# Resetting the logits accumulator between groups: a ScalarE write of a blank tile in place of the repeated TensorE bit-clearing matmuls, with the semaphores rearranged to match

A Trainium2 kernel in raw Bass, reviewed for correctness before it was run.

## The reference

~~~python
import numpy as np
import jax
import jax.numpy as jnp
def _softmax(x, axis=-1):
    return jax.nn.softmax(x, axis=axis)
def _gelu(x):
    return jax.nn.gelu(x, approximate=True)
def _silu(x):
    return jax.nn.silu(x)
def _sigmoid(x):
    return jax.nn.sigmoid(x)
def _layernorm(x, axis=-1, eps=1e-05):
    m = jnp.mean(x, axis=axis, keepdims=True)
    v = jnp.var(x, axis=axis, keepdims=True)
    return (x - m) / jnp.sqrt(v + eps)
def _scatter_add(tgt, idx, src, axis=0):
    return tgt.at[idx].add(src)
def _segment_sum(src, seg, n):
    return jax.ops.segment_sum(src, seg, n)
kernel_name = 'mk_rec_standalone_d1_rec_r8_b4fa67'
def setup_inputs(seed: int=0):
    np.random.seed(seed)
    _w = jnp.asarray
    def _rec_inputs():
        import jax
        import jax.numpy as jnp
        _rk = jax.random.key(seed)
        r_x = -9.29491e-05 + 1.00016 * jax.random.normal(jax.random.fold_in(_rk, 1), (2048, 39, 64), jnp.float32)
        return r_x
    r_x = _rec_inputs()
    def _L0_rec_setup():
        import jax, jax.numpy as jnp
        import numpy as np
        key = jax.random.key(seed)
        ks = jax.random.split(key, 4)
        B, F, D, A = (256, 39, 64, 64)
        x = jax.random.normal(ks[0], (B, F, D), dtype=jnp.float32)
        W_w = jax.random.normal(ks[1], (D, A), dtype=jnp.float32) * (1.0 / np.sqrt(D))
        b_w = jnp.zeros((A,), dtype=jnp.float32)
        W_h = jax.random.normal(ks[2], (A,), dtype=jnp.float32) * (1.0 / np.sqrt(A))
        b_h = jnp.zeros((1,), dtype=jnp.float32)
        W_p = jax.random.normal(ks[3], (D, 1), dtype=jnp.float32) * (1.0 / np.sqrt(D))
        b_p = jnp.zeros((1,), dtype=jnp.float32)
        return {'x': x, 'W_w': W_w, 'b_w': b_w, 'W_h': W_h, 'b_h': b_h, 'W_p': W_p, 'b_p': b_p}
    _L0_rec_all = _L0_rec_setup()
    _L0_rec_in = {k: v for k, v in _L0_rec_all.items() if k in ('W_w', 'b_w', 'W_h', 'b_h', 'W_p', 'b_p')}
    del _L0_rec_all
    return {'r_x': r_x, 'L0_rec_W_w': _L0_rec_in['W_w'], 'L0_rec_b_w': _L0_rec_in['b_w'], 'L0_rec_W_h': _L0_rec_in['W_h'], 'L0_rec_b_h': _L0_rec_in['b_h'], 'L0_rec_W_p': _L0_rec_in['W_p'], 'L0_rec_b_p': _L0_rec_in['b_p']}
def reference(r_x, L0_rec_W_w, L0_rec_b_w, L0_rec_W_h, L0_rec_b_h, L0_rec_W_p, L0_rec_b_p):
    import jax
    import jax.numpy as jnp
    def _L0_rec_ref(x, W_w, b_w, W_h, b_h, W_p, b_p):
        import jax, jax.numpy as jnp
        import numpy as np
        B, F, D = x.shape
        row, col = np.triu_indices(F, k=1)
        ip = x[:, row, :] * x[:, col, :]
        hidden = jax.nn.relu(jnp.einsum('bpd,da->bpa', ip, W_w) + b_w)
        logits = jnp.einsum('bpa,a->bp', hidden, W_h) + b_h[0]
        a = jax.nn.softmax(logits, axis=1)[:, :, None]
        pooled = jnp.sum(a * ip, axis=1)
        return pooled @ W_p + b_p
    y = _L0_rec_ref(r_x, L0_rec_W_w, L0_rec_b_w, L0_rec_W_h, L0_rec_b_h, L0_rec_W_p, L0_rec_b_p)
    return y
_drawn_inputs = setup_inputs
def setup_inputs(seed=0):
    import zlib
    import numpy as np
    out = dict(_drawn_inputs(seed))
    spreads = {'L0_rec_b_w': (0.0, 0.1)}
    factors = {}
    for name, (base, spread) in spreads.items():
        noise = np.random.default_rng([zlib.crc32(name.encode()), seed]).standard_normal(out[name].shape)
        drawn = base * np.exp(spread * noise) if base else spread * noise
        out[name] = jnp.asarray(drawn.astype(out[name].dtype))
    for name, factor in factors.items():
        out[name] = (out[name] * factor).astype(out[name].dtype)
    return out
~~~

## The kernel before

This version passed the check below.

~~~python
import concourse.bass as bass
from concourse import mybir
from contextlib import ExitStack
def bass_pairwise_attention_pooling(
    nc: bass.Bass,
    x: bass.AP,
    w_hidden: bass.AP,
    b_hidden: bass.AP,
    w_logit: bass.AP,
    b_logit: bass.AP,
    w_out: bass.AP,
    b_out: bass.AP,
    y: bass.AP,
):
    fp32 = mybir.dt.float32
    ALU = mybir.AluOpType
    ACT = mybir.ActivationFunctionType
    AX = mybir.AxisListType
    BATCHES, FIELDS, D = x.shape
    A = w_hidden.shape[1]
    P = 2 * D
    assert P == 128 and A == D and FIELDS % 2 == 1
    HALF = BATCHES // 2
    OFFSETS = FIELDS // 2
    PAIRS = FIELDS * OFFSETS
    WIDE = FIELDS + OFFSETS
    QUADS = 4
    STEPS = HALF // QUADS
    GROUP_STEPS = P // 2 // QUADS
    GROUPS = STEPS // GROUP_STEPS
    BLOCK_STEPS = 4
    BLOCKS = STEPS // BLOCK_STEPS
    GROUP_BLOCKS = GROUP_STEPS // BLOCK_STEPS
    ROW_DUOS = BLOCK_STEPS * QUADS // 2
    BLOCK_DUOS = 2 * ROW_DUOS
    ROWS = D + FIELDS
    TILE = 32
    LINE = 2 * TILE
    assert D == 2 * TILE and FIELDS >= TILE and WIDE <= LINE
    FIRST_FIELD = FIELDS - TILE
    PIECES = ((FIRST_FIELD, TILE), (0, FIRST_FIELD))
    assert GROUP_BLOCKS == 4
    BANK = 512
    HCOLS = (PAIRS + 1) // 2
    THIRDS = 3
    CHUNKS = THIRDS * BLOCK_STEPS
    ITEMS = CHUNKS + 1
    CROSS_AT = 2
    CHUNK = 2 * PAIRS // THIRDS
    XCOLS = ROW_DUOS * FIELDS
    LOWEST = -3.0e38
    assert XCOLS <= BANK and CHUNK <= BANK and CHUNK * THIRDS == 2 * PAIRS
    SLOTS = (1, 0, 1, 0, 2, 0, 1, 2, 0, 1, 0, 2)
    GRAM_SLOT = 2
    HELD = 7
    def place(item):
        return CROSS_AT if item == "gram" else item + (item >= CROSS_AT)
    def slot_of(item):
        return GRAM_SLOT if item == "gram" else SLOTS[item]
    def reads_before(item, v):
        others = [place(other) for other in (*range(CHUNKS), "gram") if slot_of(other) == slot_of(item)]
        same = [at for at in others if at < place(item)]
        if same:
            return ITEMS * v + max(same) + 1
        if isinstance(v, int) and v == 0:
            return None
        return ITEMS * (v - 1) + max(others) + 1
    FIRST_X = ((0, slice(0, ROW_DUOS), 2), (0, slice(ROW_DUOS, 2 * ROW_DUOS), 0), (1, slice(0, 2 * ROW_DUOS), 2))
    first_x_dram = x.rearrange("(v u b) f d -> u f v b d", v=BLOCKS, u=2)
    x_rows_dram = x.rearrange("(v p h) f (e d) -> h e f v p d", v=BLOCKS, h=2, e=2)
    gram = nc.dram_tensor("gram", [BATCHES, FIELDS, WIDE], fp32, kind="Internal").ap()
    gram_blocks = gram.rearrange("(v u p h) i w -> h u i v p w", h=2, v=BLOCKS, u=2)
    gram_rows = gram.rearrange("(t q h) i w -> h q t (i w)", h=2, q=QUADS)
    y_rows_dram = y.rearrange("(g c) o -> g (c o)", g=GROUPS)
    ctx = ExitStack()
    with ctx:
        def sb(name, shape, dt=fp32):
            return ctx.enter_context(nc.sbuf_tensor(name, shape, dt))
        def ps(name, shape):
            return ctx.enter_context(nc.psum_tensor(name, shape, fp32))
        def sem(name):
            return ctx.enter_context(nc.semaphore(name))
        w_tiles = sb("w_tiles", [P, P])
        b_col = sb("b_col", [P, 1])
        wp_col = sb("wp_col", [P, 1])
        bh_col = sb("bh_col", [P, 1])
        bp_col = sb("bp_col", [P, 1])
        head_cols = sb("head_cols", [P, 2, TILE + GROUP_STEPS - 1])
        head_w = sb("head_w", [P, BLOCK_STEPS, 2, TILE])
        ident = sb("ident", [P, P])
        first_x_rows = sb("first_x_rows", [ROWS, 2 * ROW_DUOS, D])
        x_rows = sb("x_rows", [P, BLOCK_DUOS, 2, TILE])
        x_wide = sb("x_wide", [P, BLOCK_DUOS, LINE])
        x_scaled = sb("x_scaled", [P, BLOCK_DUOS, FIELDS])
        prod = sb("prod", [P, BLOCK_STEPS, QUADS * PAIRS])
        hidden = sb("hidden", [P, BLOCK_STEPS, 2, 2 * PAIRS])
        gram_out = sb("gram_out", [P, 2, 2, ROW_DUOS, WIDE])
        values = sb("values", [P, 2 * HCOLS])
        neg_max = sb("neg_max", [P, 1])
        exp_bias = sb("exp_bias", [P, 1])
        logits_copy = sb("logits_copy", [P, 2, HCOLS])
        exps = sb("exps", [P, 2, HCOLS])
        weighted = sb("weighted", [P, 2 * HCOLS])
        exp_sum = sb("exp_sum", [P, 1])
        pooled = sb("pooled", [P, 1])
        inv_sum = sb("inv_sum", [P, 1])
        y_all = sb("y_all", [P, GROUPS])
        y_rows = sb("y_rows", [GROUPS, P])
        z = ps("z", [P, 3, 2, BANK])
        logits = ps("logits", [P, 2, BANK])
        zeroed = sem("zeroed")
        x_rows_zeroed = sem("x_rows_zeroed")
        z_cleared = sem("z_cleared")
        w_loaded = sem("w_loaded")
        head_cols_loaded = sem("head_cols_loaded")
        b_col_loaded = sem("b_col_loaded")
        wp_col_loaded = sem("wp_col_loaded")
        scalars_loaded = sem("scalars_loaded")
        head_w_ready = sem("head_w_ready")
        ident_ready = sem("ident_ready")
        first_x_loaded = [sem(f"first_x_loaded{i}") for i in range(3)]
        x_loaded = sem("x_loaded")
        x_cols_ready = sem("x_cols_ready")
        x_turned = sem("x_turned")
        x_spread = sem("x_spread")
        act_spread = sem("act_spread")
        x_scaled_ready = sem("x_scaled_ready")
        gram_wrapped = sem("gram_wrapped")
        gram_written = [sem(f"gram_written{i}") for i in range(2)]
        values_loaded = sem("values_loaded")
        first_prod_ready = sem("first_prod_ready")
        prod_ready = sem("prod_ready")
        z_claimed = sem("z_claimed")
        z_ready = sem("z_ready")
        z_read = sem("z_read")
        half_done = sem("half_done")
        logits_done = sem("logits_done")
        logits_opened = sem("logits_opened")
        max_ready = sem("max_ready")
        bias_ready = sem("bias_ready")
        logits_free = sem("logits_free")
        exps_ready = sem("exps_ready")
        pooled_ready = sem("pooled_ready")
        inv_ready = sem("inv_ready")
        y_ready = sem("y_ready")
        y_turned = sem("y_turned")
        y_rows_ready = sem("y_rows_ready")
        y_stored = sem("y_stored")
        N_SCALARS = 2
        GRAM_DMAS = 4
        VALUE_DMAS = 2 * QUADS
        block = ctx.enter_context(nc.Block())
        @block.sync
        def _(sp):
            def load(v):
                if isinstance(v, int) and v == 1:
                    sp.wait_ge(x_rows_zeroed, 1)
                else:
                    sp.wait_ge(x_spread, v + 1)
                for h in range(2):
                    for e in range(2):
                        for j, (first, rows) in enumerate(PIECES):
                            at = h * D + e * TILE
                            sp.dma_start(x_rows[at:at + rows, :, j, :],
                                         x_rows_dram[h, e, first:first + rows, bass.ds(v, 1), :, :]
                                         ).then_inc(x_loaded, 16)
            def write_gram(v, slot):
                sp.wait_ge(gram_wrapped, v + 1)
                for u in range(2):
                    for h in range(2):
                        at = (h ^ u) * D
                        sp.dma_start(gram_blocks[h, u, :, bass.ds(v, 1), :, :],
                                     gram_out[at:at + FIELDS, slot, u, :, :]).then_inc(gram_written[slot], 16)
            def load_values(g):
                if not (isinstance(g, int) and g == 0):
                    sp.wait_ge(pooled_ready, g)
                for written in gram_written:
                    sp.wait_ge(written, 16 * GRAM_DMAS * (GROUP_BLOCKS // 2) * (g + 1))
                for q in range(QUADS):
                    for h in range(2):
                        at = 32 * q + GROUP_STEPS * h
                        first = gram_rows[h, q, bass.ds(GROUP_STEPS * g, GROUP_STEPS), 1:2]
                        bands = bass.AP(first.tensor, first.offset,
                                        [first.ap[0], [WIDE + 1, FIELDS], [1, OFFSETS]])
                        sp.dma_start(values[at:at + GROUP_STEPS, 0:PAIRS].rearrange(
                            "p (i k) -> p i k", k=OFFSETS), bands).then_inc(values_loaded, 16)
            for i, (u, batches, _) in enumerate(FIRST_X):
                sp.dma_start(first_x_rows[u * D:u * D + FIELDS, batches, :],
                             first_x_dram[u, :, 0, batches, :]).then_inc(first_x_loaded[i], 16)
            for h in range(2):
                sp.dma_start(b_col[h * D:(h + 1) * D, :],
                             b_hidden.rearrange("(a o) -> a o", o=1)).then_inc(b_col_loaded, 16)
            for h in range(2):
                sp.dma_start(wp_col[h * D:(h + 1) * D, :], w_out).then_inc(wp_col_loaded, 16)
            sp.wait_ge(zeroed, 1)
            for h in range(2):
                for b in range(2):
                    at = GROUP_STEPS - 1 + GROUP_STEPS * (h ^ b)
                    sp.dma_start(head_cols[h * D:(h + 1) * D, b, at:at + 1],
                                 w_logit.rearrange("(a o) -> a o", o=1)).then_inc(head_cols_loaded, 16)
            for col, scalar in ((bh_col, b_logit), (bp_col, b_out)):
                sp.dma_start(col[:, :],
                             scalar.rearrange("(a o) -> a o", o=1).broadcast_to((P, 1))).then_inc(scalars_loaded, 16)
            load(1)
            def group(g, last=False):
                for m in range(GROUP_BLOCKS):
                    v = GROUP_BLOCKS * g + m
                    write_gram(v, m % 2)
                    if not (last and m >= GROUP_BLOCKS - 2):
                        load(v + 2)
                load_values(g)
            group(0)
            with sp.Fori(1, GROUPS - 1) as g:
                group(g)
            group(GROUPS - 1, last=True)
            sp.wait_ge(y_rows_ready, 1)
            sp.dma_start(y_rows_dram, y_rows[:, :]).then_inc(y_stored, 16)
            sp.wait_ge(y_stored, 16)
        @block.gpsimd
        def _(pool):
            nc.gpsimd.memset(ident[:, :], 0.0).then_inc(ident_ready, 1)
            pool.wait_ge(ident_ready, 1)
            nc.gpsimd.affine_select(out=ident[:, :], in_=ident[:, :], compare_op=ALU.not_equal, fill=1.0, base=0,
                                    pattern=[[-1, P]], channel_multiplier=1).then_inc(ident_ready, 1)
            def place_heads(step):
                pool.wait_ge(logits_done, step - BLOCK_STEPS + 1)
                at = GROUP_STEPS - 1 - step % GROUP_STEPS
                nc.gpsimd.tensor_copy(head_w[:, step % BLOCK_STEPS, :, :],
                                      head_cols[:, :, at:at + TILE]).then_inc(head_w_ready, 1)
            def wrap_gram(v):
                pool.wait_ge(z_read, ITEMS * v + place("gram") + 1)
                rows = gram_out[0:ROWS, v % 2, :, :, :].rearrange("p u d w -> p (u d) w")
                nc.gpsimd.tensor_copy(rows[:, :, FIELDS:WIDE], rows[:, :, 0:OFFSETS]).then_inc(gram_wrapped, 1)
            pool.wait_ge(head_cols_loaded, 16 * 4)
            for step in range(BLOCK_STEPS):
                at = GROUP_STEPS - 1 - step
                nc.gpsimd.tensor_copy(head_w[:, step, :, :], head_cols[:, :, at:at + TILE]).then_inc(head_w_ready, 1)
            wrap_gram(0)
            for step in range(BLOCK_STEPS, STEPS):
                if step % BLOCK_STEPS == BLOCK_STEPS - 1:
                    wrap_gram(step // BLOCK_STEPS)
                place_heads(step)
        @block.vector
        def _(dve):
            nc.vector.memset(head_cols[:, :, :], 0.0).then_inc(zeroed, 1)
            nc.vector.memset(z[TILE:D, GRAM_SLOT, 0, QUADS * FIELDS:XCOLS], 0.0).then_inc(z_cleared, 1)
            nc.vector.memset(x_rows[:, :, 1, :], 0.0).then_inc(x_rows_zeroed, 1)
            nc.vector.memset(values[:, PAIRS:2 * HCOLS], 0.0)
            nc.vector.memset(logits[:, 1, PAIRS - HCOLS:HCOLS], LOWEST).then_inc(logits_free, 1)
            def spread(v):
                dve.wait_ge(x_loaded, 16 * 4 * len(PIECES) * v)
                dve.wait_ge(prod_ready, BLOCK_STEPS * v)
                dve.wait_ge(z_ready, ITEMS * (v - 1) + place("gram") + 1)
                nc.vector.transpose(x_wide[:, :, :].rearrange("p q f -> p (q f)"),
                                    x_rows[:, :, :, :].rearrange("p q j d -> p (q j d)")).then_inc(x_turned, 1)
                dve.wait_ge(x_turned, v)
                nc.vector.tensor_copy(x_wide[:, :, FIELDS:WIDE], x_wide[:, :, 0:OFFSETS]).then_inc(x_spread, 1)
                nc.vector.tensor_scalar(x_scaled[:, :, :], x_wide[:, :, 0:FIELDS], wp_col[:, 0:1], None,
                                        ALU.mult).then_inc(x_scaled_ready, 1)
            def spread_first():
                dve.wait_ge(x_cols_ready, 1)
                cols = z[:, FIRST_X[0][2], 0, 0:QUADS * FIELDS].rearrange("p (q f) -> p q f", f=FIELDS)
                nc.vector.tensor_copy(x_wide[:, 0:QUADS, 0:FIELDS], cols).then_inc(x_spread, 1)
                nc.vector.tensor_copy(x_wide[:, 0:QUADS, FIELDS:WIDE], cols[:, :, 0:OFFSETS]).then_inc(x_spread, 1)
            def multiply(v, i, duos=slice(0, QUADS), ready=prod_ready):
                first, stride, count = QUADS * i + duos.start, duos.step or 1, len(range(QUADS)[duos])
                x0 = x_wide[:, first:first + 1, 0:FIELDS]
                one = bass.AP(x0.tensor, x0.offset, [x0.ap[0], [stride * LINE, count], [1, FIELDS], [0, OFFSETS]])
                x1 = x_wide[:, first:first + 1, 1:1 + FIELDS]
                other = bass.AP(x1.tensor, x1.offset, [x1.ap[0], [stride * LINE, count], [1, FIELDS], [1, OFFSETS]])
                p0 = prod[:, i, PAIRS * duos.start:PAIRS * duos.start + 1]
                out = bass.AP(p0.tensor, p0.offset, [p0.ap[0], [stride * PAIRS, count], [OFFSETS, FIELDS], [1, OFFSETS]])
                if i == 0:
                    dve.wait_ge(x_spread, v + 2)
                if not (isinstance(v, int) and v == 0):
                    dve.wait_ge(z_ready, ITEMS * (v - 1) + place(THIRDS * i + THIRDS - 1) + 1)
                elif i in (1, 2):
                    dve.wait_ge(act_spread, 2 * i)
                nc.vector.tensor_tensor(out, one, other, ALU.mult).then_inc(ready, 1)
            def find_max(g):
                if isinstance(g, int) and g == GROUPS - 1:
                    dve.wait_ge(logits_done, GROUP_STEPS * (g + 1))
                    found = logits[:, :, 0:HCOLS]
                else:
                    dve.wait_ge(logits_free, g + 2)
                    found = logits_copy[:, :, :]
                nc.vector.tensor_reduce(neg_max[:, :], found, AX.XY, ALU.max, negate=True).then_inc(max_ready, 1)
                dve.wait_ge(max_ready, g + 1)
                nc.vector.tensor_scalar(exp_bias[:, :], neg_max[:, :], bh_col[:, 0:1], bh_col[:, 0:1],
                                        ALU.subtract, ALU.add).then_inc(bias_ready, 1)
            def pool_group(g):
                dve.wait_ge(exps_ready, g + 1)
                dve.wait_ge(values_loaded, 16 * VALUE_DMAS * (g + 1))
                nc.vector.tensor_tensor_reduce(out=weighted[:, :], in0=exps[:, :, :].rearrange("p b n -> p (b n)"),
                                               in1=values[:, :], scale=1.0, scalar=0.0,
                                               op0=ALU.mult, op1=ALU.add, accum_out=pooled[:, :]).then_inc(pooled_ready, 1)
                nc.vector.reciprocal(inv_sum[:, :], exp_sum[:, :]).then_inc(inv_ready, 1)
                dve.wait_ge(pooled_ready, g + 1)
                dve.wait_ge(inv_ready, g + 1)
                nc.vector.tensor_scalar(y_all[:, bass.ds(g, 1)], pooled[:, :], inv_sum[:, 0:1], bp_col[:, 0:1],
                                        ALU.mult, ALU.add).then_inc(y_ready, 1)
            def block_work(v, to_max=None, to_pool=None, more=True):
                multiply(v, 0)
                if to_max is not None:
                    find_max(to_max)
                multiply(v, 1)
                multiply(v, 2)
                if to_pool is not None:
                    pool_group(to_pool)
                multiply(v, 3)
                if more:
                    spread(v + 1)
            def group(g):
                block_work(GROUP_BLOCKS * g + 1, to_max=g - 1)
                block_work(GROUP_BLOCKS * g + 2, to_pool=g - 1)
                block_work(GROUP_BLOCKS * g + 3)
                block_work(GROUP_BLOCKS * g + 4)
            spread_first()
            multiply(0, 0, slice(0, QUADS, 2), first_prod_ready)
            multiply(0, 0, slice(1, QUADS, 2))
            for i in range(1, BLOCK_STEPS):
                multiply(0, i)
            dve.wait_ge(wp_col_loaded, 16 * 2)
            spread(1)
            dve.wait_ge(scalars_loaded, 16 * N_SCALARS)
            for v in range(1, GROUP_BLOCKS + 1):
                block_work(v)
            with dve.Fori(1, GROUPS - 1) as g:
                group(g)
            block_work(BLOCKS - 3, to_max=GROUPS - 2)
            block_work(BLOCKS - 2, to_pool=GROUPS - 2)
            block_work(BLOCKS - 1, more=False)
            find_max(GROUPS - 1)
            pool_group(GROUPS - 1)
            dve.wait_ge(y_turned, 1)
            nc.vector.tensor_copy(y_rows[:, :].rearrange("g (t e) -> g t e", t=GROUP_STEPS),
                                  z[0:GROUPS, 0, 0, 0:P].rearrange("g (e t) -> g t e", t=GROUP_STEPS)
                                  ).then_inc(y_rows_ready, 1)
        @block.scalar
        def _(act):
            def spread_rest():
                for i, (u, batches, slot) in enumerate(FIRST_X[1:]):
                    first, end = batches.start // 2, batches.stop // 2
                    act.wait_ge(x_cols_ready, i + 2)
                    cols = z[:, slot, u, first * FIELDS:end * FIELDS].rearrange("p (q f) -> p q f", f=FIELDS)
                    wide = x_wide[:, ROW_DUOS * u + first:ROW_DUOS * u + end, :]
                    nc.scalar.copy(wide[:, :, 0:FIELDS], cols).then_inc(act_spread, 1)
                    nc.scalar.copy(wide[:, :, FIELDS:WIDE], cols[:, :, 0:OFFSETS]).then_inc(act_spread, 1)
            def rectify(v, j):
                i, k = j // THIRDS, j % THIRDS
                if k == 0 and not (isinstance(v, int) and v == 0):
                    act.wait_ge(logits_done, BLOCK_STEPS * (v - 1) + i + 1)
                act.wait_ge(z_ready, ITEMS * v + place(j) + 1)
                nc.scalar.activation(hidden[:, i, :, CHUNK * k:CHUNK * (k + 1)], z[:, slot_of(j), :, 0:CHUNK],
                                     ACT.Relu, bias=b_col[:, 0:1]).then_inc(z_read, 1)
            def copy_gram(v, slot, writes):
                act.wait_ge(z_ready, ITEMS * v + place("gram") + 1)
                if not (isinstance(writes, int) and writes == 0):
                    act.wait_ge(gram_written[slot], 16 * GRAM_DMAS * writes)
                nc.scalar.copy(gram_out[0:ROWS, slot, :, :, 0:FIELDS],
                               z[0:ROWS, GRAM_SLOT, :, 0:XCOLS].rearrange("p u (d f) -> p u d f", f=FIELDS)
                               ).then_inc(z_read, 1)
            def copy_logits(g):
                act.wait_ge(logits_opened, g + 2)
                if not (isinstance(g, int) and g == 0):
                    act.wait_ge(exps_ready, g)
                nc.scalar.copy(logits_copy[:, :, :], logits[:, :, 0:HCOLS]).then_inc(logits_free, 1)
            def exponentials(g, taken):
                act.wait_ge(bias_ready, g + 1)
                if not (isinstance(g, int) and g == 0):
                    act.wait_ge(pooled_ready, g)
                    act.wait_ge(inv_ready, g)
                nc.scalar.activation(exps[:, :, :], taken, ACT.Exp, bias=exp_bias[:, 0:1],
                                     accum_out=exp_sum[:, :]).then_inc(exps_ready, 1)
            def block_work(v, slot, writes, to_copy=None, to_exp=None):
                for j in range(CHUNKS):
                    rectify(v, j)
                    if j == CROSS_AT - 1:
                        copy_gram(v, slot, writes)
                    if j == 4 and to_copy is not None:
                        copy_logits(to_copy)
                    if j == 9 and to_exp is not None:
                        exponentials(to_exp, logits_copy[:, :, :])
            for h in range(2):
                for c in range(2):
                    act.dma_start(w_tiles[h * D:(h + 1) * D, c * A:(c + 1) * A], w_hidden).then_inc(w_loaded, 16)
            spread_rest()
            act.wait_ge(x_spread, 2)
            act.wait_ge(act_spread, 4)
            act.wait_ge(wp_col_loaded, 16 * 2)
            nc.scalar.mul(x_scaled[:, :, :], x_wide[:, :, 0:FIELDS], wp_col[:, 0:1]).then_inc(x_scaled_ready, 1)
            act.wait_ge(b_col_loaded, 16 * 2)
            block_work(0, 0, 0)
            block_work(1, 1, 0)
            block_work(2, 0, 1)
            block_work(3, 1, 1)
            with act.Fori(1, GROUPS - 1) as g:
                for m in range(GROUP_BLOCKS):
                    block_work(GROUP_BLOCKS * g + m, m % 2, GROUP_BLOCKS // 2 * g + m // 2,
                               to_copy=g - 1 if m == 0 else None, to_exp=g - 1 if m == 1 else None)
            for m in range(GROUP_BLOCKS):
                v = BLOCKS - GROUP_BLOCKS + m
                block_work(v, m % 2, v // 2, to_copy=GROUPS - 2 if m == 0 else None,
                           to_exp=GROUPS - 2 if m == 1 else None)
            exponentials(GROUPS - 1, logits[:, :, 0:HCOLS])
        @block.tensor
        def _(pe):
            def transpose(slot, u, duos):
                rows = slice(u * D, u * D + FIELDS)
                for d in duos:
                    duo = first_x_rows[rows, 2 * d:2 * d + 2, :].rearrange("f h d -> f (h d)")
                    last = nc.tensor.matmul(z[:, slot, u, FIELDS * d:FIELDS * (d + 1)], duo, ident[rows, rows],
                                            is_transpose=True, start=True, stop=True, tile_position=(u * D, 0))
                last.then_inc(x_cols_ready, 1)
            def gram_matrices(v):
                for d in range(ROW_DUOS):
                    for u in range(2):
                        for h in range(2):
                            row, col, duo = h * D, (h ^ u) * D, u * ROW_DUOS + d
                            last = nc.tensor.matmul(z[col:col + FIELDS, GRAM_SLOT, u, FIELDS * d:FIELDS * (d + 1)],
                                                    x_scaled[row:row + D, duo, :], x_wide[row:row + D, duo, 0:FIELDS],
                                                    start=True, stop=True, tile_position=(row, col))
                last.then_inc(z_ready, 1)
            def chunk(v, j):
                i, k = j // THIRDS, j % THIRDS
                for a in range(0, A, TILE):
                    for b in range(2):
                        for h in range(2):
                            row, col, first = h * D, (h ^ b) * A + a, 2 * PAIRS * b + CHUNK * k
                            last = nc.tensor.matmul(z[col:col + TILE, slot_of(j), b, 0:CHUNK],
                                                    w_tiles[row:row + D, col:col + TILE],
                                                    prod[row:row + D, i, first:first + CHUNK],
                                                    start=True, stop=True, tile_position=(row, col))
                last.then_inc(z_ready, 1)
            def hidden_layer(v, j):
                i, k = j // THIRDS, j % THIRDS
                if isinstance(v, int) and v == 0 and i == 0:
                    pe.wait_ge(first_prod_ready if k == 0 else prod_ready, 1)
                elif k == 0:
                    pe.wait_ge(prod_ready, BLOCK_STEPS * v + i + 1)
                before = reads_before(j, v)
                if before is not None:
                    pe.wait_ge(z_read, before)
                elif j == 1:
                    pe.wait_ge(act_spread, 2)
                nc.tensor.sem_inc(z_claimed, 1)
                chunk(v, j)
            def cross_work(v):
                j = CROSS_AT
                pe.wait_ge(x_scaled_ready, v + 1)
                if j % THIRDS == 0:
                    pe.wait_ge(prod_ready, BLOCK_STEPS * v + j // THIRDS + 1)
                if isinstance(v, int) and v == 0:
                    pe.wait_ge(x_spread, 2)
                    pe.wait_ge(act_spread, 4)
                else:
                    pe.wait_ge(z_read, reads_before("gram", v))
                pe.wait_ge(z_read, reads_before(j, v))
                nc.tensor.sem_inc(z_claimed, 1)
                gram_matrices(v)
                chunk(v, j)
            def open_logits():
                for b in range(2):
                    for q in range(QUADS):
                        last = nc.tensor.matmul(logits[TILE * q:TILE * (q + 1), b, HCOLS + 1:HCOLS + 3],
                                                w_tiles[b * D:(b + 1) * D, 0:TILE], w_tiles[b * D:(b + 1) * D, 0:2],
                                                start=True, stop=True, skip_group_check=True,
                                                tile_position=(b * D, TILE * q))
                last.then_inc(logits_opened, 1)
            def logit_half(e, half):
                for q in range(QUADS):
                    for c in range(2):
                        part, row, b = half ^ c, c * A, q // 2
                        first, cols = q % 2 * PAIRS + part * HCOLS, HCOLS - part
                        last = nc.tensor.matmul(logits[TILE * q:TILE * (q + 1), part, 0:cols],
                                                head_w[row:row + A, e, b, :],
                                                hidden[row:row + A, e, b, first:first + cols],
                                                start=False, stop=True, skip_group_check=True,
                                                tile_position=(row, TILE * q))
                return last
            def first_half(v, i):
                pe.wait_ge(head_w_ready, BLOCK_STEPS * v + i + 1)
                pe.wait_ge(z_read, ITEMS * v + place(THIRDS * i + THIRDS - 1) + 1)
                nc.tensor.sem_inc(z_claimed, 1)
                logit_half(i, i % 2).then_inc(half_done, 1)
            def second_half(v, i):
                pe.wait_ge(half_done, BLOCK_STEPS * v + i + 1)
                nc.tensor.sem_inc(z_claimed, 1)
                logit_half(i, 1 - i % 2).then_inc(logits_done, 1)
            def block_work(v, following=True):
                def chunks(*js):
                    for j in js:
                        if j >= HELD:
                            hidden_layer(v, j)
                        elif following:
                            hidden_layer(v + 1, j)
                chunks(7)
                pe.wait_ge(logits_free, v // GROUP_BLOCKS + 1)
                first_half(v, 0)
                chunks(8)
                second_half(v, 0)
                chunks(9)
                first_half(v, 1)
                chunks(10, 11)
                second_half(v, 1)
                chunks(0)
                first_half(v, 2)
                chunks(1)
                second_half(v, 2)
                if following:
                    cross_work(v + 1)
                chunks(3)
                first_half(v, 3)
                chunks(4)
                second_half(v, 3)
                if following:
                    with pe.If(v % GROUP_BLOCKS == GROUP_BLOCKS - 1):
                        open_logits()
                chunks(5, 6)
            pe.wait_ge(ident_ready, 2)
            pe.wait_ge(z_cleared, 1)
            for i, (u, batches, slot) in enumerate(FIRST_X):
                pe.wait_ge(first_x_loaded[i], 16)
                transpose(slot, u, range(batches.start // 2, batches.stop // 2))
            pe.wait_ge(w_loaded, 16 * 4)
            for j in range(CROSS_AT):
                hidden_layer(0, j)
            cross_work(0)
            pe.wait_ge(logits_free, 1)
            nc.tensor.sem_inc(z_claimed, 1)
            open_logits()
            for j in range(CROSS_AT + 1, HELD):
                hidden_layer(0, j)
            with pe.Fori(0, BLOCKS - 1) as v:
                block_work(v)
            block_work(BLOCKS - 1, following=False)
            pe.wait_ge(y_ready, GROUPS)
            nc.tensor.matmul(z[0:GROUPS, 0, 0, 0:P], y_all[:, :], ident[:, :],
                             is_transpose=True, start=True, stop=True).then_inc(y_turned, 1)
_INS = ['r_x', 'L0_rec_W_w', 'L0_rec_b_w', 'L0_rec_W_h', 'L0_rec_b_h', 'L0_rec_W_p', 'L0_rec_b_p']
_OUTS = [((2048, 1), 'float32')]
def kernel(**inputs):
    import numpy as _np
    import concourse.bacc as _bacc
    from concourse import mybir as _mybir
    from concourse.bass_utils import run_bass_kernel_spmd as _run
    nc = _bacc.Bacc("TRN2", target_bir_lowering=False, num_devices=1)
    arrays, args = {}, []
    for name in _INS:
        a = _np.ascontiguousarray(inputs[name])
        arrays[f"in_{name}_dram"] = a
        args.append(nc.dram_tensor(f"in_{name}_dram", a.shape, _mybir.dt.from_np(a.dtype), kind="ExternalInput").ap())
    for i, (shape, dtype) in enumerate(_OUTS):
        dt = _mybir.dt.from_np(_np.dtype(dtype))
        args.append(nc.dram_tensor(f"out_{i}_dram", shape, dt, kind="ExternalOutput").ap())
    bass_pairwise_attention_pooling(nc, *args)
    r = _run(nc, [arrays], core_ids=[0])
    return r.results[0]["out_0_dram"]
~~~

## The change

The logits of a group of 16 steps accumulate in two PSUM banks, which must start empty for each group. Until now TensorE cleared the written bits with eight small `start=True` matmuls under an `If` at every group boundary. The new version clears the bits once at the start. After that, ScalarE copies the finished logits out and writes a prepared tile of zeros, with the padding column at `LOWEST`, back into the banks, so the next group accumulates onto zero. This takes the branch and the matmuls out of TensorE's loop, and ScalarE can start the copy on `logits_done` directly.

~~~diff
--- before.py
+++ after.py
@@ -98,8 +98,9 @@
         values = sb("values", [P, 2 * HCOLS])
         neg_max = sb("neg_max", [P, 1])
         exp_bias = sb("exp_bias", [P, 1])
         logits_copy = sb("logits_copy", [P, 2, HCOLS])
+        blank = sb("blank", [P, 2, HCOLS])
         exps = sb("exps", [P, 2, HCOLS])
         weighted = sb("weighted", [P, 2 * HCOLS])
         exp_sum = sb("exp_sum", [P, 1])
         pooled = sb("pooled", [P, 1])
@@ -134,9 +135,10 @@
         z_ready = sem("z_ready")
         z_read = sem("z_read")
         half_done = sem("half_done")
         logits_done = sem("logits_done")
-        logits_opened = sem("logits_opened")
+        logits_copied = sem("logits_copied")
+        blank_ready = sem("blank_ready")
         max_ready = sem("max_ready")
         bias_ready = sem("bias_ready")
         logits_free = sem("logits_free")
         exps_ready = sem("exps_ready")
@@ -246,8 +248,11 @@
             nc.vector.memset(z[TILE:D, GRAM_SLOT, 0, QUADS * FIELDS:XCOLS], 0.0).then_inc(z_cleared, 1)
             nc.vector.memset(x_rows[:, :, 1, :], 0.0).then_inc(x_rows_zeroed, 1)
             nc.vector.memset(values[:, PAIRS:2 * HCOLS], 0.0)
             nc.vector.memset(logits[:, 1, PAIRS - HCOLS:HCOLS], LOWEST).then_inc(logits_free, 1)
+            nc.vector.memset(blank[:, 0, :], 0.0)
+            nc.vector.memset(blank[:, 1, 0:PAIRS - HCOLS], 0.0)
+            nc.vector.memset(blank[:, 1, PAIRS - HCOLS:HCOLS], LOWEST).then_inc(blank_ready, 1)
             def spread(v):
                 dve.wait_ge(x_loaded, 16 * 4 * len(PIECES) * v)
                 dve.wait_ge(prod_ready, BLOCK_STEPS * v)
                 dve.wait_ge(z_ready, ITEMS * (v - 1) + place("gram") + 1)
@@ -281,9 +286,9 @@
                 if isinstance(g, int) and g == GROUPS - 1:
                     dve.wait_ge(logits_done, GROUP_STEPS * (g + 1))
                     found = logits[:, :, 0:HCOLS]
                 else:
-                    dve.wait_ge(logits_free, g + 2)
+                    dve.wait_ge(logits_copied, g + 1)
                     found = logits_copy[:, :, :]
                 nc.vector.tensor_reduce(neg_max[:, :], found, AX.XY, ALU.max, negate=True).then_inc(max_ready, 1)
                 dve.wait_ge(max_ready, g + 1)
                 nc.vector.tensor_scalar(exp_bias[:, :], neg_max[:, :], bh_col[:, 0:1], bh_col[:, 0:1],
@@ -360,12 +365,14 @@
                 nc.scalar.copy(gram_out[0:ROWS, slot, :, :, 0:FIELDS],
                                z[0:ROWS, GRAM_SLOT, :, 0:XCOLS].rearrange("p u (d f) -> p u d f", f=FIELDS)
                                ).then_inc(z_read, 1)
             def copy_logits(g):
-                act.wait_ge(logits_opened, g + 2)
+                act.wait_ge(logits_done, GROUP_STEPS * (g + 1))
                 if not (isinstance(g, int) and g == 0):
                     act.wait_ge(exps_ready, g)
-                nc.scalar.copy(logits_copy[:, :, :], logits[:, :, 0:HCOLS]).then_inc(logits_free, 1)
+                nc.scalar.copy(logits_copy[:, :, :], logits[:, :, 0:HCOLS]).then_inc(logits_copied, 1)
+                act.wait_ge(logits_copied, g + 1)
+                nc.scalar.copy(logits[:, :, 0:HCOLS], blank[:, :, :]).then_inc(logits_free, 1)
             def exponentials(g, taken):
                 act.wait_ge(bias_ready, g + 1)
                 if not (isinstance(g, int) and g == 0):
                     act.wait_ge(pooled_ready, g)
@@ -389,8 +396,9 @@
             act.wait_ge(act_spread, 4)
             act.wait_ge(wp_col_loaded, 16 * 2)
             nc.scalar.mul(x_scaled[:, :, :], x_wide[:, :, 0:FIELDS], wp_col[:, 0:1]).then_inc(x_scaled_ready, 1)
             act.wait_ge(b_col_loaded, 16 * 2)
+            act.wait_ge(blank_ready, 1)
             block_work(0, 0, 0)
             block_work(1, 1, 0)
             block_work(2, 0, 1)
             block_work(3, 1, 1)
@@ -461,13 +469,12 @@
                 chunk(v, j)
             def open_logits():
                 for b in range(2):
                     for q in range(QUADS):
-                        last = nc.tensor.matmul(logits[TILE * q:TILE * (q + 1), b, HCOLS + 1:HCOLS + 3],
-                                                w_tiles[b * D:(b + 1) * D, 0:TILE], w_tiles[b * D:(b + 1) * D, 0:2],
-                                                start=True, stop=True, skip_group_check=True,
-                                                tile_position=(b * D, TILE * q))
-                last.then_inc(logits_opened, 1)
+                        nc.tensor.matmul(logits[TILE * q:TILE * (q + 1), b, HCOLS + 1:HCOLS + 3],
+                                         w_tiles[b * D:(b + 1) * D, 0:TILE], w_tiles[b * D:(b + 1) * D, 0:2],
+                                         start=True, stop=True, skip_group_check=True,
+                                         tile_position=(b * D, TILE * q))
             def logit_half(e, half):
                 for q in range(QUADS):
                     for c in range(2):
                         part, row, b = half ^ c, c * A, q // 2
@@ -512,11 +519,8 @@
                 chunks(3)
                 first_half(v, 3)
                 chunks(4)
                 second_half(v, 3)
-                if following:
-                    with pe.If(v % GROUP_BLOCKS == GROUP_BLOCKS - 1):
-                        open_logits()
                 chunks(5, 6)
             pe.wait_ge(ident_ready, 2)
             pe.wait_ge(z_cleared, 1)
             for i, (u, batches, slot) in enumerate(FIRST_X):
~~~

## The check

The check is the build for the chip, then a run in the instruction-level simulator with its race detector on. The run must end, and the outputs must be finite and agree with the reference within bounds. The ways it can end:

A. it passes
B. a data race: two accesses to the same memory (SBUF, PSUM or DRAM) that nothing orders, a PSUM bank conflict among them
C. a semaphore race: a wait that different increments can meet, or an increment or clear that is not ordered with a wait and can change what the wait sees
D. deadlock or hang: instructions wait on each other for ever, whether the build finds the cycle, the simulator stops, or the run times out
E. NaN or inf turns up in an output or on the way
F. wrong values: finite, but they differ from the reference by more than the check allows
G. a read of memory that was never written or still holds another tile's data, or an access out of bounds
H. the build refuses the kernel: no space, an operand or instruction that the hardware rules do not allow, or a check of the builder such as low-precision accumulation
I. the chip stops the program with an error

## The review, before the run

Sizes: PAIRS = 741, HCOLS = 371, GROUP_STEPS = 16, GROUPS = 16, BLOCKS = 64.

**Accumulation onto engine-written PSUM.** This place deserves the least trust. `open_logits()` now runs once, so group 0 finds clear bits and its first matmuls overwrite. From group 1 on, the bits are set and `start=False` matmuls add to what ScalarE wrote. The Trainium skill's PSUM page says ScalarE writes neither set nor clear the bits, and that 0 is the only seed that is safe either way. The seed is 0 on bank 0 columns 0:371 and bank 1 columns 0:370, exactly the columns `logit_half` writes (`cols = HCOLS - part`). Column 370 of bank 1 gets `LOWEST` and no matmul touches it. No other `start=True` matmul targets these banks: z takes six and logits two.

**Logits banks, PE to ACT.** `act.wait_ge(logits_done, GROUP_STEPS * (g + 1))` is met by the last matmul of `second_half(4g+3, 3)`. The old kernel already relied on the same wait for DVE's direct read of the final group. PE's next logits write is `first_half(4g+4, 0)`, behind `pe.wait_ge(logits_free, v // GROUP_BLOCKS + 1)`. So no PE write overlaps the copy or the blanking.

**ACT read, then ACT write of logits.** `act.wait_ge(logits_copied, g + 1)` stands between the two copies.

**Counts.**
- `copy_logits` runs for g = 0..13 in the loop and 14 in the tail, 15 times.
- `logits_free` ends at 1 + 15 = 16, and block 60 waits for 60//4 + 1 = 16. Blocks 0–3 wait for 1, which is the memset's increment.
- ACT's first increment follows `logits_done` ≥ 16, which PE reaches only after waiting for that memset. The two incrementing engines are therefore ordered.
- DVE waits for `logits_copied` ≥ g+1 for g = 0..14; the last group still waits for `logits_done` ≥ 256.

**Deadlock.** At ACT block v = 4g, `copy_logits(g-1)` follows `rectify(v, 4)`. It needs `second_half(v-1, 3)`, which PE issues right after `hidden_layer(v, 4)`. That chunk needs `z_read` ≥ 13v+3, supplied by `copy_gram` earlier in ACT's order. Before its `logits_free` wait, PE issues chunks 5, 6 and 7 of block v. They need `z_read` 13v+5, 13v+4 and 13v+6, all given by rectifies up to j = 4, before the copy. No cycle.

**logits_copy reuse.** The copy waits for `exps_ready` ≥ g. The previous exponentials waited for `bias_ready`, which follows DVE's max over the same tile. Safe.

**blank.** Three DVE memsets cover [0,:], [1,0:370] and [1,370:371], the whole tile. Only the last increments `blank_ready`; VectorE is strict FIFO, so the earlier two are done by then. ACT waits once, before `block_work(0)`, and nobody writes the tile again.

**Row tiles within a bank.** Without the inner `open_logits`, `second_half(v,3)` uses half 0 and the next `first_half(v+1,0)` also uses half 0. The bank-to-row-tile pairing is unchanged across the boundary, as it always was between blocks inside a group.

**Operand legality.** ScalarE writes fp32 to PSUM over two banks with a 512-element step. The shapes match at [128, 2, 371]. The Trainium skill's SBUF page records fp32 ScalarE writes with a later step of one 2 KiB row landing in the next bank of the same partition. The symbolic wait values have the form that `rectify` already uses.

**Space.** `blank` adds 2968 bytes per partition to about 132 KB. One semaphore is added net. No reference to `logits_opened` remains.

**Numerics.** 0 + x leaves the sums unchanged. `LOWEST` is finite in fp32 and was already copied by ScalarE before; its exponential is 0.

Chances: A 91%, B 3%, C 1%, D 1%, E 0.5%, F 2%, G 0.5%, H 1%, I 0%.
Forecast: A.

## The result

The version passed the check. It also gave the right result on a Trainium2 chip.

## An earlier try

An earlier version of this change failed with a data race:

~~~text
RaceCondition: Single-core race (core 0)
WRITE(logits) without proper synchronization with prior op READ(logits) which is Activation instruction #68, but this WRITE is only synchronized with Activation instructions through #64.
Prior Instruction I-1677 : ACT TensorCopy wait:S[exps_ready]>=R[Activation_tmp_1674] out=[dt.float32@logits_copy_set:[[742, 128], [1, 742]]] in=[dt.float32@logits_set:[[1024, 128], [512, 2], [1, 371]]]  update:S[logits_copied]++1
Current Instruction I-1678 : ACT TensorCopy out=[dt.float32@logits_set:[[1024, 128], [512, 2], [1, 371]]] in=[dt.float32@blank_set:[[742, 128], [1, 742]]]  update:S[logits_free]++1
~~~

From that version to this one:

~~~diff
--- before.py
+++ after.py
@@ -370,6 +370,7 @@
                 if not (isinstance(g, int) and g == 0):
                     act.wait_ge(exps_ready, g)
                 nc.scalar.copy(logits_copy[:, :, :], logits[:, :, 0:HCOLS]).then_inc(logits_copied, 1)
+                act.wait_ge(logits_copied, g + 1)
                 nc.scalar.copy(logits[:, :, 0:HCOLS], blank[:, :, :]).then_inc(logits_free, 1)
             def exponentials(g, taken):
                 act.wait_ge(bias_ready, g + 1)
~~~

## Which parts matter

Each of these was run through the same check:

- the change without its part at lines 250 to 285 (from `def spread(v):`) of the kernel before: deadlocked ("DeadlockException: Deadlock detected! / simulate(): machine quiescent with 20 timeline(s) still parked — deadlock: /   core 0 I-1180: parked on SemWait { wait: SyncWait { sync_type: semaphore, id: 126, ant_name: Some("z_ready"), wait_mode: sem_ge_imm, wait_value: Some(3), wait_reg: None }, receive_overhead_ns: 7 }")

## Why

**The read and the rewrite of `logits` on one engine.** `copy_logits` reads `logits[:, :, 0:HCOLS]` into `logits_copy` and then writes `blank` over the same bytes, both on ScalarE. An earlier try had the two copies with nothing between them. It failed: the blanking write was a race with "prior op READ(logits)", instruction #68, because the write was synchronized with Activation instructions only "through #64". This version differs from it by one line, `act.wait_ge(logits_copied, g + 1)`, and it passes. The read increments `logits_copied` once per call, for g = 0 to 14, so the value g + 1 means that this call's read has completed. A wait for g would be met before this call's read completes and would leave the race in place (not run).

**TensorE against the two copies.** Before them, ACT waits for `logits_done` at `GROUP_STEPS * (g + 1)`, the increment on the group's last logit matmul. TensorE's next write to the banks is in `first_half(4g+4, 0)`, behind `pe.wait_ge(logits_free, v // GROUP_BLOCKS + 1)`, which asks for g + 2. The memset gives 1 and each blanking copy adds 1, so the wait is met only after this group's blanking. Putting that increment on the first copy instead would let TensorE add into banks still being cleared (not run).

**The sums.** `open_logits()` now runs once. Group 0 finds clear bits and overwrites; later groups find set bits and add to ScalarE's data. The Trainium skill's page "PSUM — Partial Sum Buffer" says that engine writes leave the bits alone and that only a zero seed is right whether a bit is set or clear. `blank` is zero on columns 0:371 of bank 0 and 0:370 of bank 1, exactly where `logit_half` writes. The padding column 370 of bank 1 holds `LOWEST`, and no matmul touches it. `LOWEST` one column to the left would drown a real pair's logit; zero in the padding column would add a false term to `exp_sum` (neither was run).

**`blank`.** Three DVE memsets cover the whole tile, and only the last one increments `blank_ready`. The race report counts ordering as a prefix, "through #64", and the passing run accepted one increment for all three.

**Start-up.** The change was also run without its part at lines 250 to 285. By the hunk headers that covers both the `blank` memsets and the new wait in `find_max`. It deadlocked, with a wait parked on `z_ready` at 3. The code explains it as follows:
- ACT has `act.wait_ge(blank_ready, 1)` before `block_work(0, 0, 0)`. With no increment, it never reaches its first `rectify`.
- TensorE issues chunks 0 and 1, which bring `z_ready` to 2. `cross_work(0)` then waits for `z_read` at 1 before `gram_matrices`, and that increment belongs to ACT's first `rectify`.
- DVE, after the multiplies of block 0, waits in `spread(1)` for `z_ready` at 3, which `gram_matrices` would give.

So DVE waits for TensorE, TensorE for ACT, and ACT for the missing increment.

**Steady state.** At ACT block 4g, the copy stands after `rectify(v, 4)`. By then `z_read` is 13v + 6, enough for TensorE's chunks 4 to 7, so TensorE reaches both `second_half(v-1, 3)` and its `logits_free` wait. No cycle remains.

**Not settled.** The report names no engine for the parked wait; DVE is read from the value 3, since the other wait for that value, ACT's `copy_gram` in block 0, lies beyond the point where ACT stops. The run with the part left out removes two edits together, so it says nothing of the `find_max` wait alone. By the code, the old wait `logits_free, g + 2` would still follow the copy. No run isolates the zero seed or the reduction to one `open_logits()`.

## On a chip

A simulator pass leaves open whether the silicon's written bits and PSUM banks behave as modelled when TensorE accumulates onto ScalarE's zeros. The Trainium skill's page "PSUM — Partial Sum Buffer" supports a zero seed on trn2, and the result states that this version gave the right result on a Trainium2 chip. Nothing shown says whether the chip would go wrong without the `logits_copied` wait on ACT.

## The review in hindsight

The forecast was right. The deciding step was the check of the two ScalarE copies: "`act.wait_ge(logits_copied, g + 1)` stands between the two copies." The earlier try lacked exactly that line and raced. The counts for `logits_free` and `logits_copied`, the deadlock trace with `z_read` up to 13v + 6, and the column ranges of `blank` all agree with the code.

There is one real weakness of weight. The review gave that line a single sentence and did not say that the race detector does not take program order on ScalarE as ordering the read before the write, nor that g + 1 is the value needed. It named accumulation onto engine-written PSUM as the place of least trust, while the only failure of the change's own text shown is the same-engine read followed by a write.

The `blank_ready` wait was checked for ordering only. The run with the DVE part removed shows that it also gates ACT's first block, and through it TensorE and DVE.

## What to carry to other kernels

When one engine reads a buffer and its next instruction overwrites it, look for a semaphore wait on the read between the two; program order alone was reported as a race here. Check that the wait's value is the one this trip's read produces. When an accumulator is reset by an engine write instead of a `start=True` matmul, check that the seed is zero on every column that the matmuls write, and that the next matmul waits for the reset and not for the copy before it. A one-time wait placed ahead of an engine's main loop can stop every other engine, so find its increment first.
